# A change to a kernel

A Trainium2 kernel in Tile. Each change is traced through the code before it is run; then its result is given, and at the end why.

## The inputs

From the reference program:

~~~python
kernel_name = 'mk_hybrid_d2_jaxref_r8_a6b881'
~~~

The reference program's inputs, by name, type and shape:

~~~text
L0_attn_a_x: float32 [2, 1024, 128]
L0_attn_a_Wq: float32 [128, 128]
L0_attn_a_bq: float32 [128]
L0_attn_a_Wk: float32 [128, 128]
L0_attn_a_bk: float32 [128]
L0_attn_a_Wv: float32 [128, 128]
L0_attn_a_bv: float32 [128]
L0_attn_a_Wo: float32 [128, 128]
L0_attn_a_bo: float32 [128]
L0_attn_b_wqk: float32 [128, 128]
L0_attn_b_wov: float32 [128, 128]
L0_ffn_gate_w: float32 [8, 128]
L0_ffn_w1: float32 [8, 128, 128]
L0_ffn_b1: float32 [8, 128]
L0_ffn_w2: float32 [8, 128, 128]
L0_ffn_b2: float32 [8, 128]
L0_ffn_w3: float32 [8, 128, 128]
L0_ffn_b3: float32 [8, 128]
L0_ffn_sw1: float32 [256, 128]
L0_ffn_sw2: float32 [256, 128]
L0_ffn_sw3: float32 [128, 256]
L1_attn_a_Wq: float32 [128, 128]
L1_attn_a_bq: float32 [128]
L1_attn_a_Wk: float32 [128, 128]
L1_attn_a_bk: float32 [128]
L1_attn_a_Wv: float32 [128, 128]
L1_attn_a_bv: float32 [128]
L1_attn_a_Wo: float32 [128, 128]
L1_attn_a_bo: float32 [128]
L1_attn_a_pos_emb: float32 [1, 8, 125]
L1_attn_b_qA: float32 [4, 4, 4]
L1_attn_b_qS: float32 [4, 32, 32]
L1_attn_b_qb: float32 [128]
L1_attn_b_kA: float32 [4, 4, 4]
L1_attn_b_kS: float32 [4, 32, 32]
L1_attn_b_kb: float32 [128]
L1_attn_b_vA: float32 [4, 4, 4]
L1_attn_b_vS: float32 [4, 32, 32]
L1_attn_b_vb: float32 [128]
L1_attn_b_oA: float32 [4, 4, 4]
L1_attn_b_oS: float32 [4, 32, 32]
L1_attn_b_ob: float32 [128]
L1_attn_b_g1: float32 [128]
L1_attn_b_b1: float32 [128]
L1_attn_b_g2: float32 [128]
L1_attn_b_b2: float32 [128]
L1_ffn_Wqkv: float32 [6, 128, 3072]
L1_ffn_q_scale: float32 [6, 64]
L1_ffn_k_scale: float32 [6, 64]
L1_ffn_Wo: float32 [6, 1024, 128]
L1_ffn_ln_g: float32 [6, 128]
L1_ffn_ln_b: float32 [6, 128]
L1_ffn_W1: float32 [6, 128, 682]
L1_ffn_b1: float32 [6, 682]
L1_ffn_W2: float32 [6, 341, 128]
L1_ffn_b2: float32 [6, 128]
~~~

## The kernel

This version passes the check below. Parts that the changes do not touch are left out, as marked.

~~~python
import math
from contextlib import ExitStack
import numpy as np
import concourse.bass as bass
import concourse.tile as tile
from concourse import mybir
from concourse.bass import ds, ts
F32 = mybir.dt.float32
BF16 = mybir.dt.bfloat16
AF = mybir.ActivationFunctionType
ALU = mybir.AluOpType
AX = mybir.AxisListType
PSUM = bass.MemoryType.PSUM
P = 128
B, N, D = 2, 1024, 128
T = B * N
NBLK = T // 512
EPS = 1e-5
NEG = -1e30
HEADS, DH, WIN = 16, 8, 64
E = 8
DEPTH, LH, LD, LW = 6, 16, 64, 32
INNER = LH * LD
DI = int(D * 4 * 2 / 3)
QK_SCALE = 8.0
XW = N + 4
NT = N // P
EARLY = ("attn_a0", "ffn0", "attn_b0", "ffn0", "attn_a1")
LATE = ("ffn1", "attn_b1", "ffn1")
LN_EXP = "natural_log_exp_and_others"
FFN_ROWS = (P, P, DI - 2 * P)
class Net:
    def __init__(self, ctx, tc, t):
        self.tc, self.nc, self.t = tc, tc.nc, t
        self.cpool = ctx.enter_context(tc.tile_pool(name="const", bufs=1))
        self.small = ctx.enter_context(tc.tile_pool(name="small", bufs=4))
        self.lnp = ctx.enter_context(tc.tile_pool(name="lnp", bufs=2))
        self.xt = [self.cpool.tile([P, 512], F32, tag=f"xt{i}", name=f"xt{i}") for i in range(NBLK)]
        self.ident = self.load("ident", [P, P])
        self.eps = self.cpool.tile([P, 1], F32, tag="eps", name="eps")
        self.nc.gpsimd.memset(self.eps, EPS)
    def load(self, name, shape, pool=None, src=None, eng=None, tag=None):
        pool = pool or self.cpool
        w = pool.tile(shape, F32, tag=tag or name, name=f"{name}_sb")
        (eng or self.nc.sync).dma_start(w, self.t[name] if src is None else src)
        return w
    def load_rows(self, name, n, pool):
        return self.load(name, [P, n], pool, self.t[name].partition_broadcast(P))
    def load_early(self, pool):
        t = self.t
        def get(name):
            return self.load(name, list(t[name].shape), pool)
        self.w = {n: get(n) for n in ("a0", "a0_mask", "f0", "f0_sel", "b0", "b0_mask", "a1")}
        self.w["a0_bv"] = self.load_rows("a0_bv", D, pool)
        self.w["a1_rows"] = self.load_rows("a1_rows", 3 * D, pool)
    def read_x(self):
        nc = self.nc
        with self.tc.tile_pool(name="rx", bufs=2) as sb, self.tc.tile_pool(
            name="rxp", bufs=2, space=PSUM
        ) as ps:
            for b in range(NBLK):
                xn = sb.tile([P, 4, P], F32, tag="xn", name=f"xin{b}")
                nc.sync.dma_start(xn, self.t["x"][ts(b, 512), :].rearrange("(c p) d -> p c d", p=P))
                tp = ps.tile([P, 4, P], F32, tag="tp", name=f"xinp{b}")
                for c in range(4):
                    nc.tensor.transpose(tp[:, c, :], xn[:, c, :], self.ident)
                nc.scalar.copy(self.xt[b], tp.rearrange("p c d -> p (c d)"))
    def write_x(self):
        nc = self.nc
        with self.tc.tile_pool(name="wx", bufs=2) as sb, self.tc.tile_pool(
            name="wxp", bufs=2, space=PSUM
        ) as ps:
            for b in range(NBLK):
                tp = ps.tile([P, 4, P], F32, tag="tp", name=f"xoutp{b}")
                for c in range(4):
                    nc.tensor.transpose(tp[:, c, :], self.xt[b][:, ts(c, P)], self.ident)
                xn = sb.tile([P, 4, P], F32, tag="xn", name=f"xout{b}")
                nc.vector.tensor_copy(xn, tp)
                nc.sync.dma_start(self.t["out"][ts(b, 512), :].rearrange("(c p) d -> p c d", p=P), xn)
    def norm(self, src, dst, ps, key, gain=None, bias=None):
        self.norm_out(self.norm_in(src, ps, key), dst, ps, key, gain, bias)
    def norm_in(self, src, ps, key, tag="tp", by_exp=False):
        nc = self.nc
        tp = ps.tile([P, 4, P], F32, tag=tag, name=f"ln_in_{key}")
        for c in range(4):
            nc.tensor.transpose(tp[:, c, :], src[:, ts(c, P)], self.ident)
        st = self.small.tile([P, 4, 6], F32, tag="ln_st", name=f"ln_st_{key}")
        mv = self.small.tile([P, 4, 2], F32, tag="ln_mv", name=f"ln_mv_{key}")
# ... lines 89 to 91 left out
        rs = self.small.tile([P, 4], F32, tag="ln_rs", name=f"ln_rs_{key}")
# ... lines 93 to 98 left out
        xn = self.lnp.tile([P, 4, P], F32, tag="ln_xn", name=f"ln_xn_{key}")
# ... lines 100 to 104 left out
    def norm_out(self, xn, dst, ps, key, gain=None, bias=None, tag="tp"):
        nc = self.nc
        tq = ps.tile([P, 4, P], F32, tag=tag, name=f"ln_out_{key}")
        for c in range(4):
            nc.tensor.transpose(tq[:, c, :], xn[:, c, :], self.ident)
        flat = tq.rearrange("p c d -> p (c d)")
        if gain is None:
            nc.scalar.copy(dst, flat)
        else:
            nc.scalar.activation(dst, flat, AF.Identity, bias=bias, scale=gain)
    def to_psum(self, ps, tag, src, name, n=4):
        tp = ps.tile([P, 4, P], F32, tag=tag, name=name)
        for c in range(n):
            self.nc.tensor.transpose(tp[:, c, :], src(c), self.ident)
        return tp
    def attn_a0(self, key):
        nc, tc = self.nc, self.tc
        scale = 1.0 / math.sqrt(DH)
        with ExitStack() as ctx:
            wp = ctx.enter_context(tc.tile_pool(name="a0w", bufs=1))
            sb = ctx.enter_context(tc.tile_pool(name="a0s", bufs=2))
            ps = ctx.enter_context(tc.tile_pool(name="a0ps", bufs=2, space=PSUM))
            wp2 = ctx.enter_context(tc.tile_pool(name="a0av", bufs=1, space=PSUM))
# ... lines 128 to 133 left out
            def blk(b, k):
                return slice(WIN + 512 * k, WIN + 512 * (k + 1))
            xn, qT, kT, v = [], [], [], []
            for b in range(B):
                xn.append(wp.tile([P, WIN + N], F32, tag=f"xn{b}", name=f"a0xn{b}"))
                qT.append(wp.tile([P, 4, N], F32, tag=f"q{b}", name=f"a0q{b}"))
                kT.append(wp.tile([P, 4, WIN + N], F32, tag=f"k{b}", name=f"a0k{b}"))
                v.append(wp.tile([P, N // WIN, D], F32, tag=f"v{b}", name=f"a0v{b}"))
                nc.gpsimd.memset(xn[b][:, 0:WIN], 0.0)
                nc.gpsimd.memset(kT[b][:, :, 0:WIN], 0.0)
            for b in range(B):
                for k in range(2):
                    self.norm(self.xt[2 * b + k], xn[b][:, blk(b, k)], ps, f"{key}_{b}_{k}")
                    for g in range(4):
                        pq = ps.tile([P, 512], F32, tag="sc", name=f"a0pq{b}{k}{g}", bufs=4)
# ... lines 149 to 152 left out
                        pk = ps.tile([P, 512], F32, tag="sc", name=f"a0pk{b}{k}{g}", bufs=4)
# ... lines 154 to 157 left out
                    for c4 in range(2 * k, 2 * k + 2):
                        pv = ps.tile([P, 4, D], F32, tag="sc", name=f"a0pv{b}{c4}", bufs=4)
# ... lines 160 to 167 left out
            avs = [wp2.tile([P, 4, P], F32, tag=f"av{i}", name=f"a0av{i}") for i in range(2)]
            for av in avs:
                nc.vector.memset(av, 0.0)
            for b in range(B):
                for k in range(2):
                    oT = sb.tile([P, 4, 512], F32, tag="oT", name=f"a0oT{b}{k}")
                    for a in range(4 * k, 4 * k + 4):
                        self.chunk_attention(b, a, qT[b], kT[b], v[b], oT[:, :, ts(a - 4 * k, P)], avs[a % 2], mask, scale, sb, ps)
                    y = ps.tile([P, 512], F32, tag="tp", name=f"a0y{b}{k}")
# ... lines 177 to 180 left out
    def chunk_attention(self, b, a, qT, kT, v, oT, av, mask, scale, sb, ps):
        nc = self.nc
        pr = sb.tile([P, 16, P], F32, tag="pr", name=f"a0pr{b}{a}")
        mx = self.small.tile([P, 16], F32, tag="mx16", name=f"a0mx{b}{a}")
        scs = [ps.tile([P, 4, P], F32, tag="sc", name=f"a0sc{b}{a}{j}", bufs=4) for j in range(4)]
# ... lines 186 to 203 left out
        sm = self.small.tile([P, 16], F32, tag="sm16", name=f"a0sm{b}{a}")
        nc.vector.tensor_reduce(sm, pr, AX.X, ALU.add)
        nc.vector.reciprocal(sm, sm)
        nc.gpsimd.tensor_tensor(pr, pr, sm[:, :, None].to_broadcast([P, 16, P]), ALU.mult)
        pT = []
        for j in range(4):
            tp = self.to_psum(ps, "tp", lambda g: pr[:, 4 * j + g, :], f"a0tp{b}{a}{j}")
            t = sb.tile([P, 4, P], F32, tag="pT", name=f"a0pT{b}{a}{j}", bufs=6)
            nc.scalar.copy(t, tp)
            pT.append(t)
        for g in range(4):
            for c in range(2):
                for j in range(4):
                    nc.tensor.matmul(
                        av[ds(32 * j, DH), g, ts(c, WIN)], v[:, 2 * a + c, ts(4 * g + j, DH)],
                        pT[j][:, g, ts(c, WIN)], start=True, stop=True,
                    )
        nc.scalar.copy(oT, av)
    def ffn0(self, key):
        nc, tc = self.nc, self.tc
        NT = T // P
        with ExitStack() as ctx:
            cp = ctx.enter_context(tc.tile_pool(name=f"f0c_{key}", bufs=1))
            sb = ctx.enter_context(tc.tile_pool(name=f"f0s_{key}", bufs=3))
            ps = ctx.enter_context(tc.tile_pool(name=f"f0ps_{key}", bufs=4, space=PSUM))
# ... lines 229 to 237 left out
            lg = ps.tile([P, NT, E], F32, tag="m", name=f"lg_{key}")
            for k in range(NBLK):
                x = cp.tile([P, 512], F32, tag=f"xn{k}", name=f"f0xn_{key}_{k}")
# ... lines 241 to 244 left out
            def tl(name, shape=(P, NT, E)):
                return cp.tile(list(shape), F32, tag=name, name=f"{name}_{key}")
            def over_e(v):
                return v[:, :, None].to_broadcast([P, NT, E])
            s, m = tl("s"), tl("m", (P, NT))
            sel4 = tl("sel", (P, NT, 4, 32))
            nc.gpsimd.memset(sel4, 0.0)
            nc.vector.tensor_reduce(m, lg, AX.X, ALU.max)
            nc.vector.tensor_tensor(s, lg, over_e(m), ALU.subtract)
# ... lines 254 to 273 left out
            for k in range(NBLK):
                tp = ps.tile([P, 4, P], F32, tag="tp", name=f"f0ts_{key}_{k}")
# ... lines 276 to 279 left out
                sT = sb.tile([P, 512], F32, tag="sT", name=f"f0sT_{key}_{k}", bufs=2)
                nc.scalar.copy(sT, tp.rearrange("p c t -> p (c t)"))
                def bank(name, tag="m"):
                    return ps.tile([P, 512], F32, tag=tag, name=f"f0{name}_{key}_{k}")
                def mm(name, l, r):
                    out = bank(name)
                    nc.tensor.matmul(out, l, r, start=True, stop=True)
                    return out
                yz = bank("yz", "tp")
                for c in range(2):
                    p1 = mm(f"s1{c}", sw1[:, ts(c, P)], xn[k])
                    p2 = mm(f"s2{c}", sw2[:, ts(c, P)], xn[k])
                    g = sb.tile([P, 512], F32, tag="h", name=f"f0g_{key}_{k}_{c}")
# ... lines 293 to 296 left out
                for e4 in range(0, E, 4):
# ... lines 298 to 302 left out
                    for r in range(4):
                        x = sb.tile([P, 512], F32, tag="xe", name=f"f0x_{key}_{k}_{e4}_{r}", bufs=6)
                        nc.vector.tensor_tensor(x, pb[r], xn[k], ALU.mult)
                        xe.append(x)
                    for r2 in range(0, 4, 2):
# ... lines 308 to 313 left out
                        for r in range(2):
# ... lines 315 to 317 left out
                            h = sb.tile([P, 512], F32, tag="h", name=f"f0h_{key}_{k}_{e}")
                            nc.scalar.activation(h, ph, AF.Silu, bias=b1[:, e : e + 1])
                            x3 = sb.tile([P, 512], F32, tag="x3", name=f"f0x3_{key}_{k}_{e}")
# ... lines 321 to 324 left out
                            )
                            nc.gpsimd.tensor_tensor(self.xt[k], self.xt[k], x3, ALU.add)
    def attn_b0(self, key):
        nc, tc = self.nc, self.tc
        with ExitStack() as ctx:
            cp = ctx.enter_context(tc.tile_pool(name="b0c", bufs=1))
            sb = ctx.enter_context(tc.tile_pool(name="b0s", bufs=2))
            ps = ctx.enter_context(tc.tile_pool(name="b0ps", bufs=2, space=PSUM))
            wqk, wov = self.w["b0"][:, 0:D], self.w["b0"][:, D : 2 * D]
            causal = self.w["b0_mask"]
            xn = [cp.tile([P, N], F32, tag=f"xn{b}", name=f"b0xn{b}") for b in range(B)]
            qT = [cp.tile([P, N], F32, tag=f"q{b}", name=f"b0q{b}") for b in range(B)]
            xw = [cp.tile([P, N // P, D], F32, tag=f"xw{b}", name=f"b0xw{b}") for b in range(B)]
            for b in range(B):
                for k in range(2):
                    x = xn[b][:, ts(k, 512)]
                    self.norm(self.xt[2 * b + k], x, ps, f"{key}_{b}_{k}")
                    pq = ps.tile([P, 512], F32, tag="tp", name=f"b0pq{b}{k}")
                    nc.tensor.matmul(pq, wqk, x, start=True, stop=True)
                    nc.scalar.copy(qT[b][:, ts(k, 512)], pq)
                    pw = ps.tile([P, 4, D], F32, tag="tp", name=f"b0pw{b}{k}")
# ... lines 346 to 348 left out
            for b in range(B):
                for i in range(N // P):
                    n = P * (i + 1)
                    sc = ps.tile([P, N], F32, tag="sc", name=f"b0sc{b}{i}")
# ... lines 353 to 358 left out
                    mx = self.small.tile([P, 1], F32, tag="bmx", name=f"b0mx{b}{i}")
                    nc.vector.tensor_reduce(mx, sc[:, 0:n], AX.X, ALU.max, negate=True)
                    pr = sb.tile([P, N], F32, tag="pr", name=f"b0pr{b}{i}")
                    sm = self.small.tile([P, 1], F32, tag="bsm", name=f"b0sm{b}{i}")
                    nc.scalar.activation(pr[:, 0:n], sc[:, 0:n], AF.Exp, bias=mx, accum_out=sm)
                    nc.vector.reciprocal(sm, sm)
                    y = ps.tile([P, D], F32, tag="y", name=f"b0y{b}{i}", bufs=1)
                    for c in range(0, i + 1, 4):
                        m = min(4, i + 1 - c)
                        tp = self.to_psum(ps, "tp", lambda j: pr[:, ts(c + j, P)], f"b0tp{b}{i}{c}", m)
                        pT = sb.tile([P, 4, P], F32, tag="pT", name=f"b0pT{b}{i}{c}", bufs=3)
# ... lines 370 to 374 left out
                    o = sb.tile([P, D], F32, tag="o", name=f"b0o{b}{i}")
                    nc.vector.tensor_scalar(o, y, sm, None, ALU.mult)
                    tp = ps.tile([P, 4, P], F32, tag="tp", name=f"b0to{b}{i}")
# ... lines 378 to 380 left out
    def pair_dots(self, sb, qkv, key):
        nc = self.nc
        dots = sb.tile([P, 2, 2, P], F32, tag="dots", name=f"dots_{key}", bufs=1)
        for s in range(2):
            for t in range(2):
                pd = sb.tile([P, 8, P], F32, tag="pd", name=f"pd_{key}_{s}{t}")
                nc.gpsimd.tensor_tensor(
                    pd, qkv[:, ts(s, 8), 0:D], qkv[:, ts(t, 8), D : 2 * D], ALU.mult
                )
# ... lines 390 to 393 left out
    def pair_mix(self, sb, qkv, weight, key):
        nc = self.nc
        out = sb.tile([P, 16, D], F32, tag="mix", name=f"mix_{key}", bufs=1)
        def split(x):
            return x.rearrange("p c (h d) -> p c h d", d=DH)
        for s in range(2):
            part = sb.tile([P, 8, D], F32, tag="pd", name=f"part_{key}_{s}")
            dst = out[:, ts(s, 8), :]
            for t, (eng, to) in enumerate(((nc.vector, dst), (nc.gpsimd, part))):
                wt = weight(s, t).rearrange("p (c h) -> p c h", h=HEADS)
                eng.tensor_tensor(
# ... lines 405 to 409 left out
    def attn_a1(self, key):
        nc, tc = self.nc, self.tc
        scale = 1.0 / DH**0.5
        with ExitStack() as ctx:
            cp = ctx.enter_context(tc.tile_pool(name="a1c", bufs=1))
            sb = ctx.enter_context(tc.tile_pool(name="a1s", bufs=2))
            ps = ctx.enter_context(tc.tile_pool(name="a1ps", bufs=2, space=PSUM))
            w, rows = self.w["a1"], self.w["a1_rows"]
            wqkv, wo, bq, bo = w[:, 0:384], w[:, 384:512], w[:, 512:513], w[:, 513:514]
            emb, heads = w[:, 514:517], w[:, 517:533]
            pe = cp.tile([P, 3, HEADS], F32, tag="pe", name="a1pe")
            nc.gpsimd.tensor_tensor(
                pe, emb[:, :, None].to_broadcast([P, 3, HEADS]),
                heads[:, None, :].to_broadcast([P, 3, HEADS]), ALU.mult,
            )
            qkv = cp.tile([P, 16, 3 * D], F32, tag="qkv", name="a1qkv")
            li = cp.tile([P, 3, 16, HEADS], F32, tag="li", name="a1li")
            for k in range(NBLK):
                x = sb.tile([P, 512], F32, tag="xn", name=f"a1xn{k}")
                self.norm(self.xt[k], x, ps, f"{key}_{k}")
                pq = ps.tile([P, 512], F32, tag="pj", name=f"a1pq{k}", bufs=3)
                nc.tensor.matmul(pq, wqkv[:, 0:D], x, start=True, stop=True)
                qT = sb.tile([P, 512], F32, tag="qT", name=f"a1qT{k}")
                nc.scalar.activation(qT, pq, AF.Identity, bias=bq)
                pl = ps.tile([P, 4, 3, HEADS], F32, tag="pj", name=f"a1pl{k}", bufs=3)
# ... lines 435 to 437 left out
                for c in range(4):
                    pj = ps.tile([P, 3 * D], F32, tag="pj", name=f"a1pj{k}{c}", bufs=3)
                    nc.tensor.matmul(pj, x[:, ts(c, P)], wqkv, start=True, stop=True)
                    nc.vector.tensor_tensor(qkv[:, 4 * k + c, :], pj, rows, ALU.add)
            dots = self.pair_dots(sb, qkv, key)
            def tl(name, n=2):
                return cp.tile([P, n, P], F32, tag=name, name=f"a1{name}")
            gate = cp.tile([P, 2, 2, P], F32, tag="gate", name="a1gate")
# ... lines 446 to 462 left out
            pr = cp.tile([P, 2, 2, P], F32, tag="pr", name="a1pr")
# ... lines 464 to 466 left out
            for k in range(NBLK):
                tp = self.to_psum(ps, "tp", lambda c: mix[:, 4 * k + c, :], f"a1to{k}")
                oT = sb.tile([P, 512], F32, tag="qT", name=f"a1oT{k}")
                nc.scalar.copy(oT, tp.rearrange("p c t -> p (c t)"))
                y = ps.tile([P, 512], F32, tag="pj", name=f"a1y{k}", bufs=3)
                nc.tensor.matmul(y, wo, oT, start=True, stop=True)
                nc.vector.scalar_tensor_tensor(self.xt[k], y, bo, self.xt[k], ALU.add, ALU.add)
    def attn_b1(self, key):
# ... lines 475 to 478 left out
        with ExitStack() as ctx:
            cp = ctx.enter_context(tc.tile_pool(name="b1c", bufs=1))
            sb = ctx.enter_context(tc.tile_pool(name="b1s", bufs=2))
            ps = ctx.enter_context(tc.tile_pool(name="b1ps", bufs=2, space=PSUM))
# ... lines 483 to 486 left out
            w = cp.tile([P, 4, 4, 32], F32, tag="w", name="b1w")
            for n in range(4):
                to = w if n == 0 else sb.tile([P, 4, 4, 32], F32, tag="wn", name=f"b1w{n}")
                nc.gpsimd.tensor_tensor(
                    to, fa[:, :, n, :, None].to_broadcast([P, 4, 4, 32]),
                    fs[:, :, n, None, :].to_broadcast([P, 4, 4, 32]), ALU.mult,
                )
                if n:
                    nc.gpsimd.tensor_tensor(w, w, to, ALU.add)
            wf = w.rearrange("p m j l -> p (m j l)")
            qn = []
            qkv = cp.tile([P, 16, 3 * D], F32, tag="qkv", name="b1qkv")
            for k in range(NBLK):
                x = sb.tile([P, 512], F32, tag="xn", name=f"b1xn{k}")
                self.norm(self.xt[k], x, ps, f"{key}_{k}")
                xq = cp.tile([P, 512], F32, tag=f"qn{k}", name=f"b1qn{k}")
                self.norm(x, xq, ps, f"{key}_{k}q", col[:, 0:1], col[:, 1:2])
                qn.append(xq)
                for c in range(4):
                    pj = ps.tile([P, 3 * D], F32, tag="pj", name=f"b1pj{k}{c}", bufs=3)
                    nc.tensor.matmul(pj[:, 0:D], xq[:, ts(c, P)], wf[:, 0:D], start=True, stop=True)
                    nc.tensor.matmul(
                        pj[:, D : 3 * D], x[:, ts(c, P)], wf[:, D : 3 * D], start=True, stop=True
                    )
                    nc.vector.tensor_tensor(qkv[:, 4 * k + c, :], pj, rows, ALU.add)
            qk = qkv[:, :, 0 : 2 * D]
            nc.scalar.activation(qk, qk, AF.Relu)
            dots = self.pair_dots(sb, qkv, key)
            for s in range(2):
                for t in range(2):
                    both = float(sn[s]) * float(sn[t]) + float(cs[s]) * float(cs[t])
                    nc.vector.tensor_scalar_mul(dots[:, s, t, :], dots[:, s, t, :], both)
            z = cp.tile([P, 2, P], F32, tag="z", name="b1z")
            nc.vector.tensor_tensor(z, dots[:, :, 0, :], dots[:, :, 1, :], ALU.add)
            nc.vector.tensor_scalar_max(z, z, 1e-6)
            nc.vector.reciprocal(z, z)
            for t in range(2):
                nc.vector.tensor_tensor(dots[:, :, t, :], dots[:, :, t, :], z, ALU.mult)
            mix = self.pair_mix(sb, qkv, lambda s, t: dots[:, s, t, :], key)
            for k in range(NBLK):
                tp = self.to_psum(ps, "tp", lambda c: mix[:, 4 * k + c, :], f"b1to{k}")
                nc.vector.tensor_tensor(qn[k], tp.rearrange("p c t -> p (c t)"), qn[k], ALU.add)
                o = sb.tile([P, 512], F32, tag="xn", name=f"b1o{k}")
                self.norm(qn[k], o, ps, f"{key}_{k}o", col[:, 2:3], col[:, 3:4])
                y = ps.tile([P, 512], F32, tag="pj", name=f"b1y{k}", bufs=3)
                nc.tensor.matmul(y, wf[:, 3 * D : 4 * D], o, start=True, stop=True)
                nc.vector.scalar_tensor_tensor(o, y, col[:, 4:5], o, ALU.add, ALU.add)
                nc.gpsimd.tensor_tensor(self.xt[k], self.xt[k], o, ALU.add)
    def ffn1(self, key):
        with ExitStack() as ctx:
            Layers(ctx, self, key).run()
class Layers:
    def __init__(self, ctx, net, key):
        self.net, self.nc, self.tc, self.t, self.key = net, net.nc, net.tc, net.t, key
        self.small, self.ident = net.small, net.ident
        nc = self.nc
        def pool(name, bufs, **kw):
            return ctx.enter_context(self.tc.tile_pool(name=f"{name}_{key}", bufs=bufs, **kw))
        cp = pool("f1c", 1)
        self.wp = pool("f1w", 2)
        self.qp = pool("f1q", 2)
        self.sp = pool("f1s", 2)
        self.hp = pool("f1h", 2)
        self.ps = pool("f1ps", 2, space=PSUM)
        self.pj = pool("f1pj", 4, space=PSUM)
        self.cols = net.load("f1_cols", [P, DEPTH, 9], cp)
        mask = net.load("band", [P, 2, 64], cp)
        self.wide = cp.tile([P, 2, 512], BF16, tag="wide", name=f"wide_{key}")
        nc.vector.tensor_copy(
            self.wide.rearrange("p n (h k) -> p n h k", k=64),
            mask[:, :, None, :].to_broadcast([P, 2, 8, 64]),
        )
        self.identb = cp.tile([P, 32], BF16, tag="identb", name=f"identb_{key}")
        nc.gpsimd.memset(self.identb, 0.0)
        for r in range(2):
            rows = slice(64 * r, 64 * r + 32)
            nc.vector.tensor_copy(self.identb[rows, :], self.ident[rows, rows])
        self.least = cp.tile([P, 2], F32, tag="least", name=f"least_{key}")
        nc.gpsimd.memset(self.least[:, 0:1], 1e-24)
        nc.gpsimd.memset(self.least[:, 1:2], -1e-24)
        self.x = [
            [cp.tile([P, XW], F32, tag=f"x{b}{n}", name=f"x_{key}_{b}{n}") for n in range(2)]
            for b in range(B)
        ]
        for b in range(B):
            for x in self.x[b]:
                nc.gpsimd.memset(x[64:128, 0:1], 0.0)
        self.w = {}
        self.rot = {}
        self.st = {}
    def run(self):
        nc, net = self.nc, self.net
        self.load_layer(0)
        self.load_ffn(0)
        for b in range(B):
            for k in range(2):
                src = self.hp.tile([P, 512], F32, tag="fxn", name=f"xn_{self.key}_{b}_{k}")
                net.norm(net.xt[2 * b + k], src, self.ps, f"{self.key}_{b}_{k}")
                x = self.x[b][0]
                nc.vector.tensor_copy(x[0:64, ts(k, 512)], src[0:64, :])
                nc.vector.tensor_copy(x[64:128, ds(1 + 512 * k, 512)], src[64:128, :])
        EngineType = mybir.EngineType
        with self.tc.manual_schedule(
            engines={EngineType.PE, EngineType.Activation, EngineType.DVE, EngineType.Pool}
        ):
            nc.scalar.preload_act_table_set(LN_EXP)
            self.turns()
        for b in range(B):
            for k in range(2):
                dst = net.xt[2 * b + k]
                for lo, col in ((0, 0), (64, 1)):
                    rows = slice(lo, lo + 64)
                    nc.vector.tensor_tensor(
                        dst[rows, :], dst[rows, :], self.x[b][0][rows, ds(col + 512 * k, 512)], ALU.add
                    )
    def turns(self):
        last = DEPTH * B * NT
        for n in range(-2, last + 6):
            def do(stage, m, *args):
                if 0 <= m < last:
                    stage(m, *args)
            do(self.outputs, n - 1)
            do(self.scores, n)
            do(self.front, n + 2, 0, 0)
            do(self.project_v, n + 1, 0)
            do(self.features, n - 1, 0)
            do(self.front, n + 2, 0, 1)
            do(self.features, n - 1, 1)
            do(self.exps, n)
            do(self.project_v, n + 1, 1)
            do(self.rotate, n + 2, 0)
            do(self.heads, n + 1, 0, 0)
            do(self.front, n + 2, 1, 0)
            do(self.sums, n)
            do(self.heads, n + 1, 0, 1)
            do(self.project_out, n - 1)
            do(self.probabilities, n, 0)
            for part in range(5):
                m = n - 5 - part
                if m % 4 == 0:
                    do(self.gated, m, part)
            do(self.probabilities, n, 1)
            do(self.front, n + 2, 1, 1)
            do(self.heads, n + 1, 1, 0)
            do(self.rotate, n + 2, 1)
            do(self.heads, n + 1, 1, 1)
            do(self.norms, n + 2)
    def load_layer(self, i):
        nc, t, key = self.nc, self.t, self.key
        w = {}
        w["qkv"] = self.wp.tile([P, 3 * INNER], F32, tag="wqkv", name=f"wqkv_{key}_{i}")
        for c in range(3):
            nc.sync.dma_start(w["qkv"][:, ts(c, INNER)], t["Wqkv"][i, :, ts(c, INNER)])
        w["qks"] = self.wp.tile([P, 4 * LD], F32, tag="qks", name=f"qks_{key}_{i}")
        nc.sync.dma_start(w["qks"], t["qk_scale"][i : i + 1, :].partition_broadcast(P))
        w["o"] = self.wp.tile([P, 8, D], F32, tag="wo", name=f"wo_{key}_{i}")
        nc.sync.dma_start(w["o"], t["Wo"][i].rearrange("(c p) e -> p c e", p=P))
        self.w[i] = w
    def load_ffn(self, i):
        nc, t, key, w = self.nc, self.t, self.key, self.w[i]
        w["1"] = self.wp.tile([P, 2 * DI], F32, tag="w1", name=f"w1_{key}_{i}", bufs=1)
        nc.sync.dma_start(w["1"], t["W1"][i])
        w["2"] = self.wp.tile([P, 3, D], F32, tag="w2", name=f"w2_{key}_{i}", bufs=1)
        nc.sync.dma_start(w["2"][:, 0:2, :], t["W2"][i, 0:256, :].rearrange("(c p) e -> p c e", p=P))
        nc.sync.dma_start(w["2"][0 : DI - 256, 2, :], t["W2"][i, 256:DI, :])
    def load_rotary(self, i, half):
        nc = self.nc
        rot = self.wp.tile([P, 4, 4 * LD], F32, tag=f"rot{half}", name=f"rot_{self.key}_{i}_{half}", bufs=1)
        nc.sync.dma_start(rot, self.t["rotary"][:, ts(half, 4), :])
        nc.gpsimd.tensor_tensor(
            rot, rot, self.w[i]["qks"][:, None, :].to_broadcast([P, 4, 4 * LD]), ALU.mult
        )
        self.rot[i, half] = rot
    @staticmethod
    def place(m):
        return m // (B * NT), m // NT % B, m % NT
    def name(self, m):
        return "{}_{}_{}_{}".format(self.key, *self.place(m))
    def front(self, m, s, u):
        nc, qp = self.nc, self.qp
        i, b, a = self.place(m)
        key, half = self.name(m), [P, LH, LD // 2]
        if (s, u) == (0, 0):
            if a % 4 == 0 and b == 0:
                self.load_rotary(i, a // 4)
            st = self.st[m] = {"r": []}
            st["ss"] = self.small.tile([P, 32], F32, tag="ss", name=f"ss_{key}")
        st = self.st[m]
        if u == 0:
            for n in ("sq", "t1", "t2"):
                st[n] = qp.tile([P, 2, LH, LD // 2], F32, tag=n, name=f"{n}_{key}_{s}")
        sq, t1, t2 = st["sq"], st["t1"], st["t2"]
        tabs = self.rot[i, a // 4][:, a % 4, :].rearrange("p (k s d) -> p k s d", k=2, d=LD)[:, :, s, :]
        pj = self.pj.tile(half, F32, tag="pj", name=f"pj_{key}_{s}_{u}")
        nc.tensor.matmul(
            pj.rearrange("p h d -> p (h d)"), self.x[b][0][:, ts(a, P)],
            self.w[i]["qkv"][:, ds(INNER * s + 512 * u, 512)], start=True, stop=True,
        )
        nc.scalar.activation(sq[:, u], pj, AF.Square)
        for k, to in ((0, t1[:, u]), (1, t2[:, 1 - u])):
            w = u if k == 0 else 1 - u
            nc.vector.tensor_tensor(
                to, pj, tabs[:, k, None, ts(w, LD // 2)].to_broadcast(half), ALU.mult
            )
    def rotate(self, m, s):
        nc, st, key = self.nc, self.st[m], self.name(m)
        sq = st["sq"]
        nc.gpsimd.tensor_tensor(sq[:, 0], sq[:, 0], sq[:, 1], ALU.add)
        nc.vector.tensor_reduce(st["ss"][:, ts(s, LH)], sq[:, 0], AX.X, ALU.add)
        r = self.qp.tile([P, LH, 2, LD // 2], F32, tag="raw", name=f"raw_{key}_{s}", bufs=4)
        nc.gpsimd.tensor_tensor(r.rearrange("p h u d -> p u h d"), st["t1"], st["t2"], ALU.add)
        st["r"].append(r.rearrange("p h u d -> p h (u d)"))
    def norms(self, m):
        nc, st = self.nc, self.st[m]
        rn = self.small.tile([P, 32], F32, tag="rn", name=f"rn_{self.name(m)}")
        nc.scalar.activation(rn, st["ss"], AF.Relu, bias=self.least[:, 1:2])
        nc.scalar.activation(rn, rn, AF.Ln, bias=self.least[:, 0:1])
        nc.scalar.activation(rn, rn, AF.Exp, scale=-0.5)
        for s, r in enumerate(st["r"]):
            nc.gpsimd.tensor_tensor(
                r, r, rn[:, ts(s, LH), None].to_broadcast([P, LH, LD]), ALU.mult
            )
    def heads(self, m, s, c):
        nc, qp = self.nc, self.qp
        key, st = self.name(m), self.st[m]
        a = self.place(m)[2]
        if (s, c) == (0, 0):
            st["q"] = qp.tile([P, 8, P], F32, tag="qT", name=f"qT_{key}")
            if a == 0:
                st["k"] = qp.tile([P, 8, LW + P], F32, tag="kT", name=f"kT_{key}")
                nc.gpsimd.memset(st["k"][:, :, 0:LW], 0.0)
        flat = st["r"][s].rearrange("p h d -> p (h d)")
        tp = self.ps.tile([P, 4, P], F32, tag="tp", name=f"tqk_{key}_{s}_{c}")
        for j in range(4):
            nc.tensor.transpose(tp[:, j, :], flat[:, ts(4 * c + j, P)], self.ident)
        to = st["q"][:, ts(c, 4), :] if s == 0 else st["k"][:, ts(c, 4), LW:]
        nc.scalar.copy(to, tp)
        if (s, c) == (1, 1) and a < NT - 1:
            nxt = self.st[m + 1]["k"] = qp.tile([P, 8, LW + P], F32, tag="kT", name=f"kT_{self.name(m + 1)}")
            nc.gpsimd.tensor_copy(nxt[:, :, 0:LW], st["k"][:, :, P : P + LW])
    def project_v(self, m, r):
        nc, qp = self.nc, self.qp
        i, b, a = self.place(m)
        key, st = self.name(m), self.st[m]
        if r == 0:
            st["v"] = qp.tile([P, 2, 512], F32, tag="v", name=f"v_{key}")
        v = st["v"]
        pj = self.pj.tile([P, 512], F32, tag="pj", name=f"pv_{key}_{r}")
        nc.tensor.matmul(
            pj, self.x[b][0][:, ts(a, P)],
            self.w[i]["qkv"][:, ds(2 * INNER + 512 * r, 512)], start=True, stop=True,
        )
        nc.scalar.copy(v[:, r, :], pj)
        if r == 0:
            return
        w = st["vw"] = qp.tile([P, 4, 512], F32, tag="vw", name=f"vw_{key}")
        for r in range(2):
            for c in range(4):
                nc.sync.dma_start(w[ds(64 * r + 32, 32), c, :], v[ts(c, 32), r, :])
                to = w[ds(64 * r, 32), c, :]
                if c:
                    nc.sync.dma_start(to, v[ts(c - 1, 32), r, :])
                elif a == 0:
                    nc.gpsimd.memset(to, 0.0)
                else:
                    nc.sync.dma_start(to, self.st[m - 1]["v"][96:128, r, :])
    def scores(self, m):
        nc = self.nc
        key, st = self.name(m), self.st[m]
        pr = st["p"] = self.sp.tile([P, 2, 8, 64], F32, tag="pr", name=f"pr_{key}", bufs=1)
        mx = self.small.tile([P, 2, 8], F32, tag="mx", name=f"mx_{key}")
        sc = [self.ps.tile([P, 8, 64], F32, tag="big", name=f"sc_{key}_{j}") for j in range(2)]
        first = self.place(m)[2] == 0
        for c in range(4):
            for j in range(2):
                rows = slice(64 * j, 64 * j + 64)
                nc.tensor.matmul(
                    sc[j][ts(c, 32)].rearrange("p h k -> p (h k)"), self.identb[rows, :],
                    self.wide[rows, 1 if first and c == 0 else 0, :], start=True, stop=False,
                )
        for hp in range(8):
            for c in range(4):
                for j in range(2):
                    rows = slice(64 * j, 64 * j + 64)
                    nc.tensor.matmul(
                        sc[j][ts(c, 32), hp, :], st["q"][rows, hp, ts(c, 32)],
                        st["k"][rows, hp, ds(32 * c, 64)], start=False, stop=(hp == 7),
                    )
        for j in range(2):
            nc.vector.tensor_reduce(mx[:, j], sc[j], AX.X, ALU.max)
            nc.vector.tensor_tensor(
                pr[:, j], sc[j], mx[:, j, :, None].to_broadcast([P, 8, 64]), ALU.subtract
            )
    def exps(self, m):
        for j in range(2):
            p = self.st[m]["p"][:, j]
            self.nc.scalar.activation(p, p, AF.Exp, scale=QK_SCALE)
    def sums(self, m):
        nc, key = self.nc, self.name(m)
        sm = self.small.tile([P, 16], F32, tag="sm", name=f"sm_{key}")
        nc.vector.tensor_reduce(sm, self.st[m]["p"].rearrange("p j h k -> p (j h) k"), AX.X, ALU.add)
        inv = self.st[m]["inv"] = self.small.tile([P, 2, 4, 2], F32, tag="inv", name=f"inv_{key}")
        nc.vector.reciprocal(inv, sm.rearrange("p (j q r) -> p r q j", j=2, r=2))
    def probabilities(self, m, j):
        nc = self.nc
        key, st = self.name(m), self.st[m]
        if j == 0:
            st["pT"] = []
        tp = self.ps.tile([P, 4, P], F32, tag="tp", name=f"tpr_{key}_{j}")
        for q in range(4):
            nc.tensor.transpose(
                tp[:, q, :], st["p"][:, j, 2 * q : 2 * q + 2, :].rearrange("p r k -> p (r k)"), self.ident
            )
        pt = self.sp.tile([P, 4, P], F32, tag="pT", name=f"pT_{key}_{j}", bufs=4)
        nc.scalar.copy(pt, tp)
        st["pT"].append(pt)
    def outputs(self, m):
        nc = self.nc
        key, st = self.name(m), self.st[m]
        av = [self.pj.tile([P, 4, 2, LD], F32, tag="pj", name=f"av_{key}_{r}") for r in range(2)]
        for q in range(4):
            for j in range(2):
                for c in range(4):
                    for r in range(2):
                        rows = slice(64 * r, 64 * r + 64)
                        nc.tensor.matmul(
                            av[r][ts(c, 32), q, j, :], st["pT"][j][rows, q, ts(c, 32)],
                            st["vw"][rows, c, ts(2 * q + j, LD)], start=True, stop=True,
                        )
        st["on"] = self.sp.tile([P, 2, 4, 2, LD], F32, tag="on", name=f"on_{key}", bufs=1)
        for r in range(2):
            nc.vector.tensor_tensor(
                st["on"][:, r], av[r],
                st["inv"][:, r, :, :, None].to_broadcast([P, 4, 2, LD]), ALU.mult,
            )
    def features(self, m, r):
        nc, key, st = self.nc, self.name(m), self.st[m]
        if r == 0:
            st["o"] = self.qp.tile([P, 8, P], F32, tag="outT", name=f"outT_{key}")
        out = st["o"].rearrange("p (q r) t -> p r q t", r=2)
        tp = self.ps.tile([P, 4, P], F32, tag="tp", name=f"to_{key}_{r}")
        for q in range(4):
            nc.tensor.transpose(
                tp[:, q, :], st["on"][:, r, q].rearrange("p j d -> p (j d)"), self.ident
            )
        nc.scalar.copy(out[:, r], tp)
    def add_to(self, dst, src, y, t0, n, bias=None):
        nc = self.nc
        for lo, col in ((0, t0), (64, 1 + t0)):
            rows = slice(lo, lo + 64)
            if bias is None:
                nc.vector.tensor_tensor(dst[rows, ds(col, n)], y[rows, :], src[rows, ds(col, n)], ALU.add)
            else:
                nc.vector.scalar_tensor_tensor(
                    dst[rows, ds(col, n)], y[rows, :], bias[rows, :], src[rows, ds(col, n)],
                    ALU.add, ALU.add,
                )
    def project_out(self, m):
        i, b, a = self.place(m)
        st = self.st[m]
        y = self.pj.tile([P, 512], F32, tag="pj", name=f"y_{self.name(m)}")
        for c in range(8):
            self.nc.tensor.matmul(
                y[:, 0:P], self.w[i]["o"][:, c, :], st["o"][:, c, :], start=(c == 0), stop=(c == 7)
            )
        self.add_to(self.x[b][1], self.x[b][0], y[:, 0:P], P * a, P)
        if m % (B * NT) == NT:
            self.next_layer(i + 1)
        self.st.pop(m - 2, None)
    def next_layer(self, i):
        if i < DEPTH:
            self.load_layer(i)
    def gated(self, m, part):
        nc, net, hp, ps = self.nc, self.net, self.hp, self.pj
        i, b, a = self.place(m)
        key, st = self.name(m), self.st.setdefault(("f", m), {})
        x0, x1 = self.x[b]
        col, w1, w2 = self.cols[:, i, :], self.w[i].get("1"), self.w[i].get("2")
        rows = list(enumerate(FFN_ROWS))
        if part == 0:
            st["n"] = net.norm_in(x1[:, ds(P * a, 512)], ps, f"f{key}", tag="pj", by_exp=True)
        if part == 1:
            st["x"] = hp.tile([P, 512], F32, tag="fxn", name=f"fxn_{key}")
            net.norm_out(st["n"], st["x"], ps, f"f{key}", col[:, 6:7], col[:, 7:8], tag="pj")
        if part == 2:
            h = st["h"] = hp.tile([P, 3, 512], F32, tag="fh", name=f"fh_{key}", bufs=1)
            for c, n in rows:
                pg = ps.tile([P, 512], F32, tag="pj", name=f"fg_{key}_{c}")
                nc.tensor.matmul(pg[0:n], w1[:, ds(DI + P * c, n)], st["x"], start=True, stop=True)
                nc.scalar.activation(h[0:n, c, :], pg[0:n], AF.Gelu, bias=col[0:n, 3 + c : 4 + c])
            nc.scalar.preload_act_table_set(LN_EXP)
        if part == 3:
            for c, n in rows:
                h = st["h"][0:n, c, :]
                pa = ps.tile([P, 512], F32, tag="pj", name=f"fa_{key}_{c}")
                nc.tensor.matmul(pa[0:n], w1[:, ds(P * c, n)], st["x"], start=True, stop=True)
                nc.vector.scalar_tensor_tensor(h, pa[0:n], col[0:n, c : c + 1], h, ALU.add, ALU.mult)
        if part == 4:
            y = ps.tile([P, 512], F32, tag="pj", name=f"fy_{key}")
            for c, n in rows:
                nc.tensor.matmul(y, w2[0:n, c, :], st["h"][0:n, c, :], start=(c == 0), stop=(c == 2))
            self.add_to(x0, x1, y, P * a, 512, col[:, 8:9])
            del self.st["f", m]
            if (b, a) == (B - 1, NT - 4) and i < DEPTH - 1:
                self.load_ffn(i + 1)
def network(tc, t):
    with ExitStack() as ctx:
        net = Net(ctx, tc, t)
        net.read_x()
        with tc.tile_pool(name="early", bufs=1) as pool:
            net.load_early(pool)
            for n, name in enumerate(EARLY):
                getattr(net, name)(f"e{n}")
        for n, name in enumerate(LATE):
            getattr(net, name)(f"l{n}")
        net.write_x()
def _rotary():
    f = np.float32
    half = np.arange(0, LD, 2, dtype=f)
    inv_freq = f(1.0) / np.power(f(10000.0), half / f(LD))
    pos = np.arange(N, dtype=f)
    freqs = pos[:, None] * inv_freq[None, :]
    freqs = np.concatenate([freqs, freqs], -1)
    base = (half + f(0.4 * LD)) / f(1.4 * LD)
    power = (pos - f(N // 2)) / f(LW // 2)
    scale = np.power(base[None, :], power[:, None])
    scale = np.concatenate([scale, scale], -1)
    cos, sin = np.cos(freqs), np.sin(freqs)
    sin[:, : LD // 2] *= -1
    inv = f(1.0) / scale
    tab = np.stack([cos * scale, cos * inv, sin * scale, sin * inv], 1).reshape(N // P, P, 4 * LD)
    return np.ascontiguousarray(tab.transpose(1, 0, 2)).astype(f)
def _band():
    q, k = np.arange(P)[:, None] % 32, np.arange(64)[None, :]
    ok = (k <= q + LW) & (k >= q)
    m = np.zeros((P, 2, 64), np.float32)
    m[:, 0] = np.where(ok, 0.0, NEG)
    m[:, 1] = m[:, 0]
    m[:, 1] = np.where(ok & (k >= LW), 0.0, NEG)
    return m
def _constants():
    return {
        "ident": np.eye(P, dtype=np.float32),
        "rotary": _rotary(),
        "band": _band(),
        "a0_mask": np.where(
            (np.arange(P)[:, None] < WIN) & (np.arange(P)[None, :] < WIN), NEG, 0.0
        ).astype(np.float32),
        "b0_mask": np.where(np.arange(P)[None, :] > np.arange(P)[:, None], NEG, 0.0).astype(np.float32),
    }
def _columns(v, width=P):
    v = np.asarray(v)
    out = np.zeros((-(-v.size // width) * width,), v.dtype)
    out[: v.size] = v
    return out.reshape(-1, width).T
def _layout(a):
    f = np.float32
    t = {"x": a["L0_attn_a_x"].reshape(T, D)}
    def spread(v):
        out = np.zeros((4, 4, 32) + v.shape[1:], f)
        out[:, :, :DH] = v.reshape((4, 4, DH) + v.shape[1:])
        return out.reshape((4, P) + v.shape[1:])
# ... lines 949 to 959 left out
    desc = np.tile(np.arange(E, 0, -1, dtype=f), (P, 1))
# ... lines 961 to 970 left out
    n = "L1_attn_a_"
    heads = np.repeat(np.eye(HEADS, dtype=f), DH, axis=0)
    t["a1"] = np.concatenate(
        [a[n + w] for w in ("Wq", "Wk", "Wv", "Wo")]
        + [_columns(a[n + "bq"]), _columns(a[n + "bo"])]
        + [np.tile(a[n + "pos_emb"][0, :, 0:3], (HEADS, 1)), heads],
# ... lines 977 to 981 left out
    t["b1_s"] = np.stack([np.tile(a[n + m + "S"].transpose(1, 0, 2), (4, 1, 1)) for m in "qkvo"], 1)
# ... lines 983 to 986 left out
    w = a["L1_ffn_Wqkv"]
    wv = w[:, :, 2 * INNER :].reshape(DEPTH, D, LH // 4, 2, 2 * LD).transpose(0, 1, 3, 2, 4)
    wqk = w[:, :, : 2 * INNER].reshape(DEPTH, D, 2, LH, 2, LD // 2).transpose(0, 1, 2, 4, 3, 5)
    t["Wqkv"] = np.concatenate(
        [wqk.reshape(DEPTH, D, 2 * INNER), wv.reshape(DEPTH, D, INNER)], 2
    )
    qs, ks = a["L1_ffn_q_scale"], a["L1_ffn_k_scale"]
    roll = lambda v: np.roll(v, LD // 2, axis=-1)
    t["qk_scale"] = np.concatenate([qs, ks, roll(qs), roll(ks)], -1)
    b1 = a["L1_ffn_b1"]
# ... lines 997 to 1010 left out
def kernel(**inputs):
# ... lines 1012 to 1016 left out
    t = {
        k: nc.dram_tensor(f"in_{k}", v.shape, mybir.dt.from_np(v.dtype), kind="ExternalInput").ap()
        for k, v in arrays.items()
    }
    t["out"] = nc.dram_tensor("out", (T, D), F32, kind="ExternalOutput").ap()
# ... lines 1022 to 1026 left out
~~~

## The check

Each version is built for the chip and then run in the instruction-level simulator with its race detector on. The run must end, and the outputs must be finite and agree with the reference within bounds. A version can fail by a data race, a semaphore race, a deadlock, NaN or inf, wrong values, a read of memory that it has not written, or a refusal by the build. The simulator fills memory that was never written with NaN and refuses most reads of bytes that still belong to an earlier tile. Tile gives a tile its slot at its first write; tiles of one tag take their slots in the order in which the code first writes them, while other ready work may be reordered; a deadlock over slots is found when the kernel is built.

## Change 1, to the kernel above

~~~diff
--- before.py
+++ after.py
@@ -605,31 +605,31 @@
             def do(stage, m, *args):
                 if 0 <= m < last:
                     stage(m, *args)
+            do(self.scores, n)
+            do(self.features, n - 2, 1)
+            do(self.front, n + 2, 0, 0)
+            do(self.heads, n + 1, 0, 0)
+            do(self.project_out, n - 2)
+            do(self.front, n + 2, 0, 1)
+            do(self.heads, n + 1, 0, 1)
+            do(self.exps, n)
+            do(self.front, n + 2, 1, 0)
+            do(self.rotate, n + 2, 0)
+            do(self.project_v, n, 0)
             do(self.outputs, n - 1)
-            do(self.scores, n)
-            do(self.front, n + 2, 0, 0)
-            do(self.project_v, n + 1, 0)
-            do(self.features, n - 1, 0)
-            do(self.front, n + 2, 0, 1)
-            do(self.features, n - 1, 1)
-            do(self.exps, n)
-            do(self.project_v, n + 1, 1)
-            do(self.rotate, n + 2, 0)
-            do(self.heads, n + 1, 0, 0)
-            do(self.front, n + 2, 1, 0)
+            do(self.heads, n + 1, 1, 0)
+            do(self.project_v, n, 1)
+            do(self.probabilities, n, 0)
             do(self.sums, n)
-            do(self.heads, n + 1, 0, 1)
-            do(self.project_out, n - 1)
-            do(self.probabilities, n, 0)
             for part in range(5):
                 m = n - 5 - part
                 if m % 4 == 0:
                     do(self.gated, m, part)
+            do(self.heads, n + 1, 1, 1)
+            do(self.front, n + 2, 1, 1)
             do(self.probabilities, n, 1)
-            do(self.front, n + 2, 1, 1)
-            do(self.heads, n + 1, 1, 0)
+            do(self.features, n - 1, 0)
             do(self.rotate, n + 2, 1)
-            do(self.heads, n + 1, 1, 1)
             do(self.norms, n + 2)
     def load_layer(self, i):
         nc, t, key = self.nc, self.t, self.key
@@ -803,7 +803,7 @@
     def outputs(self, m):
         nc = self.nc
         key, st = self.name(m), self.st[m]
-        av = [self.pj.tile([P, 4, 2, LD], F32, tag="pj", name=f"av_{key}_{r}") for r in range(2)]
+        av = [self.ps.tile([P, 4, 2, LD], F32, tag="big", name=f"av_{key}_{r}") for r in range(2)]
         for q in range(4):
             for j in range(2):
                 for c in range(4):
~~~

### Trace

1. The diff, hunk by hunk.
   - Hunk 1 reorders `turns`. `outputs(n-1)` moves after `exps`, and `project_v` moves from m=n+1 to m=n. `project_out` and `features(.,1)` move to n-2, and `features(n-1,0)` goes near the end. The `heads` calls move, and `front(n+2,1,0)` is now just before `rotate(n+2,0)`. Tags touched include v, vw, outT, on, qT, kT, pT, tp, pj, big and sq/t1/t2, along with the `st` entries.
   - Hunk 2 moves the `av` tiles from pool `pj` (4 banks) to `ps` tag "big" (2 banks, shared with `sc`).

2. PSUM space: "tp" has 2, "big" 2 and "pj" 4 slots of 2 KiB. An `av` tile of [P,4,2,64] fp32 is 2048 bytes, so the total stays at 8 banks.

3. Can `sc` and `av` block each other in "big"? In turn n, `scores(n)` writes both `sc` tiles, and DVE reads them in the same call by `tensor_reduce` and the subtract. `outputs(n-1)` then writes `av[0]` and `av[1]`, which DVE reads in the same call into `on`. Each release precedes the next first write in code order, so no cycle forms. On accumulation, every quadrant of `sc` begins with a `start=True` mask matmul over all 512 columns, so bits left by `av` do not matter; the Trainium skill states that such a matmul clears its bank and quadrants.

4. `on` has bufs=1. `on(n-1)` is written in turn n, read by `features(n-1,0)` late in turn n and by `features(n-1,1)` early in turn n+1. `outputs(n)` writes the next one after that. Closed by `do(self.features, n - 2, 1)` preceding `do(self.outputs, n - 1)`.

5. v and vw have bufs=2. `v_n` takes the slot of `v_{n-2}`, last read by `project_v(n-1,1)` through `self.st[m - 1]["v"]` in turn n-1. `vw_n` is read by `outputs(n)` in turn n+1. `self.st.pop(m - 2, None)` in turn n removes entry n-4, which is no longer used.

6. Layer boundaries, with i=0. Chunk 0 has `project_out(3)` in turn 5, before `gated(0,0)` in that turn. Part 4 for m=4 runs in turn 13, and `front(16)` starts in turn 14. For b=1, part 4 of m=12 runs in turn 21 and `front(24)` in turn 22. `load_layer(1)` falls in turn 10, still ahead of turn 14. The last `gated` part runs at n=last+5, which the range includes.

7. kT: `k_m` is first written in turn m-2 by `heads(m-1,1,1)`, after `scores(m-2)` opened that turn. `st[m+1]` exists because `front(n+2,0,0)` precedes it.

8. sq, t1 and t2: does `rotate(n+2,0)` still meet the tiles of s=0? The names in `st` carry no s:
   `if u == 0: for n in ("sq", "t1", "t2"): st[n] = qp.tile(...)`.
   Take n=-2, m=0:
   - `front(0,0,0)` binds the s=0 tiles and writes `sq[:,0]`, `t1[:,0]` and `t2[:,1]`.
   - `front(0,0,1)` writes `sq[:,1]`, `t1[:,1]` and `t2[:,0]`, completing them.
   - `front(0,1,0)` has u=0, so it rebinds `st["sq"]`, `st["t1"]` and `st["t2"]` to the s=1 tiles. It writes only `sq[:,0]`, `t1[:,0]` and `t2[:,1]` there.
   - `rotate(0,0)` takes `sq = st["sq"]`, now the s=1 tile.

   Its first instruction is `nc.gpsimd.tensor_tensor(sq[:, 0], sq[:, 0], sq[:, 1], ALU.add)`. The only writer of `sq[:,1]` in that tile is `front(0,1,1)`, which comes later in the turn. The engines are under `manual_schedule`, and no dependency can bring a later write before this read.

9. The same call then adds all of `st["t1"]` and `st["t2"]`, of which `t1[:,1]` and `t2[:,0]` are also unwritten. In the old order `rotate(n+2,0)` came before `front(n+2,1,0)`, so the binding was still s=0. No line in `front` or `rotate` restores it.

10. What do those bytes hold? In the first trip the second slot of each tag has had no write in this pool. They are either never-written bytes or bytes of an earlier stage's tile. On later trips they belong to an older tile of the tag. Even were the read allowed, the query values would come from key data, so values would be wrong too.

11. Ranking: the slots, banks and layer timings close. The certain fault, on every schedule and in the very first turn, is the Pool read of `sq[:,1]` in `rotate(0,0)` before any write to it. NaN in later results and wrong values would only follow from that. The forecast is a refused read of unwritten or foreign bytes.

Verdict before the run: it reads memory that it has not written, or goes out of bounds (chance of passing: 3 in 100).

### Result

The version read memory that it had not written, or went out of bounds.

~~~text
RuntimeError: Attempt to read data for sbuf tensor sq_l0_0_0_0_1_5046 (id: 631) accessed memory that's potentially conflicting with
  - a1xn2_4648 (line 428, 
~~~

## Trying a fix

Steps 8 and 9 found this fault. The refused tensor `sq_l0_0_0_0_1` is the s=1 `sq` tile of m=0 in `ffn1("l0")`; `a1xn2`, with line 428, is the older `attn_a1` tile on those bytes. The message is cut there. `rotate` must precede the rebinding.

~~~diff
--- before.py
+++ after.py
@@ -614,6 +614,6 @@
             do(self.heads, n + 1, 0, 1)
             do(self.exps, n)
+            do(self.rotate, n + 2, 0)
             do(self.front, n + 2, 1, 0)
-            do(self.rotate, n + 2, 0)
             do(self.project_v, n, 0)
             do(self.outputs, n - 1)
~~~

`rotate(n+2,0)` now meets the s=0 tiles after both of their `front` calls, and `rotate(n+2,1)` still follows `front(n+2,1,1)`. The swap adds no tile: two slots each of `sq`, `t1` and `t2` and four of `raw` suffice. The later reads of `v`, `on`, `outT`, `kT` and the shared `big` banks close on recount. What remains is a fault in the moved stages that the early refusal hid, such as a race around the asynchronous `vw` copies, and it looks unlikely. Chance of passing: 91 in 100.

The patched version passed the check.

The run confirms that the refused read is gone and that the reordered stages pass together; it does not prove each move alone, and the patched version was not run on a chip. The patch cures the fault: each half is summed from its own finished tile. It gives up one swap of the change, so `front(n+2,1,0)` no longer precedes `rotate(n+2,0)`. Putting `s` into the `st` keys in `front` and `rotate` is another place to mend.

## Why change 1 failed

The deciding rule is the check's: most reads of bytes that still belong to an earlier tile are refused, and this Pool read is one of them. `rotate` takes whichever tile `st["sq"]`, `st["t1"]` and `st["t2"]` name when it is traced. Before the change, only its place between `front(n+2,0,1)` and `front(n+2,1,0)` made that the s=0 tile.

A chip would be harmed (not run): by the code, the query half would be built from stale bytes and key products.

The trace in hindsight. The forecast was right, and step 8 decided it. Step 10's doubt whether the bytes were never written or foreign is settled: they were foreign, from a tile of `attn_a1`. Step 6 holds at "Part 4 for m=4 runs in turn 13": `gated` for m=4 covers batch 0's second half, with part 0 in turn 9 and part 4 in turn 4+5+4 = 13; m=12 gives 21 likewise. `load_layer(1)` comes from `project_out(8)` at n=10, as stated. Step 7 describes chunks after the first; for a=0, `heads(m,0,0)` writes `k_m` first, in turn m-1, which closes too. The patched version keeps the slot and bank layout of steps 2 to 7.

To carry over. When a reorder of software-pipelined stages lets a second half start before the first is consumed, check each dictionary entry that passes tiles between stages: a key without the half's index is rebound to the newer, partly written tile.
